# A change to a kernel

A Trainium2 kernel in Tile for eight cores. Each change is traced through the code before it is run; then its result is given, and at the end why.

## The inputs

From the reference program:

~~~python
kernel_name = 'mk_macaron_d1_jaxref_r8_c119d0'
~~~

The reference program's inputs, by name, type and shape, before any split over the cores:

~~~text
L0_attn_hidden_states: bfloat16 [4, 512, 256]
L0_attn_wq_a: bfloat16 [256, 64]
L0_attn_q_a_norm_w: bfloat16 [64]
L0_attn_wq_b: bfloat16 [64, 2048]
L0_attn_wkv_a: bfloat16 [256, 128]
L0_attn_kv_a_norm_w: bfloat16 [64]
L0_attn_wkv_b: bfloat16 [64, 2048]
L0_attn_wo: bfloat16 [1024, 256]
L0_ffn_gate_kernel: bfloat16 [256, 8]
L0_ffn_w0_kernel: bfloat16 [8, 256, 512]
L0_ffn_w1_kernel: bfloat16 [8, 256, 512]
L0_ffn_wo_kernel: bfloat16 [8, 512, 256]
~~~

## The kernel

This version passes the check below. Parts that the changes do not touch are left out, as marked.

~~~python
import contextlib
import functools
import math
import ml_dtypes
import numpy as np
import concourse.bass as bass
from concourse import mybir
from concourse.libnrt import (
    PhysicalAddress,
    get_dma_mask_from_physical,
    logical_to_physical_core_id,
)
P = 128
BF = mybir.dt.bfloat16
F32 = mybir.dt.float32
I32 = mybir.dt.int32
ACT = mybir.ActivationFunctionType
ALU = mybir.AluOpType
NE, EMB, MLP, NH, T = 8, 256, 512, 16, 256
NP = NH // 2
SCALE = 128 ** -0.5
KVW = 512 + 130
CAP = 64
CAP1 = 56
ALL = [list(range(8))]
EXPSET = "natural_log_exp_and_others"
def input_shard_spec():
    return {"L0_attn_hidden_states": (("core_a", "core_b"), "hbm", None)}
def _rope_tables():
    dim, seq, base, factor, orig = 64, 512, 10000.0, 40.0, 512
    def mscale(scale, m):
        return 1.0 if scale <= 1 else 0.1 * m * math.log(scale) + 1.0
# ... lines 33 to 35 left out
    def corr(n):
        return dim * math.log(orig / (n * 2 * math.pi)) / (2 * math.log(base))
# ... lines 38 to 49 left out
def _phys(logical, node):
    return logical_to_physical_core_id(logical, node, trn_type="TRN2")
def kernel(tc, ins, outs):
    nc = tc.nc
    V, S, G, PE, SP = nc.vector, nc.scalar, nc.gpsimd, nc.tensor, nc.sync
    ET = mybir.EngineType
# ... lines 56 to 74 left out
    with (
        tc.sbuf_pool(name="w", bufs=1) as wp,
        tc.sbuf_pool(name="a", bufs=1) as ap_,
        tc.sbuf_pool(name="wk", bufs=4) as wk,
        tc.psum_pool(name="ps", bufs=4) as ps,
        tc.psum_pool(name="pm", bufs=4) as pm,
        contextlib.ExitStack() as stack,
    ):
        peer = ap_.tile([P, KVW], BF, name="peer")
        gat = ap_.tile([P, 8, 2, EMB], BF, name="gat")
        dwarm = wp.tile([P, 512], BF, name="dwarm")
        V.memset(dwarm[:], 0.0)
        V.memset(gat[:, 0:5], 0.0)
        G.memset(gat[:, 5:8], 0.0)
        cc = stack.enter_context(tc.collective(replica_groups=ALL, shared_outs=[peer[:], gat[:]], sems=3))
        rv_kv, rv_o0, rv_o1 = cc.sems
        stack.enter_context(tc.manual_schedule(engines={ET.PE, ET.Activation, ET.DVE, ET.Pool}))
        x_sb = ap_.tile([P, 2, EMB], BF, name="x_sb")
        cst = wp.tile([P, 320], BF, name="cst")
        idb, tri, iota = cst[:, 0:128], cst[:, 128:256], cst[:, 256:320]
        SP.dma_start(out=x_sb[:, 0, :], in_=x_in[0, 0:P])
        wg16 = wp.tile([P, 2, NE], BF, name="wg16")
        S.dma_start(out=x_sb[:, 1, :], in_=x_in[0, P:T])
        S.dma_start(out=cst[:], in_=cst_d[:, :])
        wgf = wp.tile([P, 2, 2, NE], F32, name="wgf")
        ones = wp.tile([P, P], BF, name="ones")
        idf = wp.tile([P, P], F32, name="idf")
        G.memset(ones[:], 1.0)
        w0 = [wp.tile([P, 2, MLP], BF, name=f"w0_{e}") for e in range(NE)]
        w1 = [wp.tile([P, 2, MLP], BF, name=f"w1_{e}") for e in range(NE)]
        wo = [wp.tile([P, 4, EMB], BF, name=f"wo_{e}") for e in range(NE)]
        def load_expert(e, out_proj=True):
            SP.dma_start(out=w0[e][:], in_=ins["L0_ffn_w0_kernel"][e].rearrange("(k p) m -> p k m", p=P))
            SP.dma_start(out=w1[e][:], in_=ins["L0_ffn_w1_kernel"][e].rearrange("(k p) m -> p k m", p=P))
            if out_proj:
                load_out(e)
        def load_out(e):
            SP.dma_start(out=wo[e][:], in_=ins["L0_ffn_wo_kernel"][e].rearrange("(k p) m -> p k m", p=P))
        wqn = wp.tile([64, NH, 64], BF, name="wqn")
        WA = wp.tile([P, 4, 4, 64], BF, name="WA")
        wkn = wp.tile([64, NH, 64], BF, name="wkn")
        wvn = wp.tile([64, NH, 64], BF, name="wvn")
        wao = wp.tile([P, NP, EMB], BF, name="wao")
        wa = wp.tile([P, 2, 192], BF, name="wa")
        wac = wp.tile([P, 2, 256], BF, name="wac")
        nw = wp.tile([P, 2], BF, name="nw")
        ktab = wp.tile([P, 2, 2, 64], F32, name="ktab")
        qtab = wp.tile([P, 3, T], F32, name="qtab")
        SP.dma_start(out=wg16[:], in_=ins["L0_ffn_gate_kernel"].rearrange("(k p) e -> p k e", p=P))
        load_expert(0)
        load_expert(1)
        half = SP.partition_id() % 2
        for e in range(2, NE):
            load_expert(e, e < 6)
# ... lines 129 to 131 left out
        wkvb = ins["L0_attn_wkv_b"].rearrange("r (h d) -> r h d", h=NH)
        SP.dma_start(out=wa[:, :, 0:64], in_=ins["L0_attn_wq_a"].rearrange("(k p) n -> p k n", p=P))
        SP.dma_start(out=wa[:, :, 64:192], in_=ins["L0_attn_wkv_a"].rearrange("(k p) n -> p k n", p=P))
        SP.dma_start(out=wqn[:], in_=wqb[:, :, 0:64])
        SP.dma_start(out=wkn[:], in_=wkvb[:, :, 0:64])
        SP.dma_start(out=ktab[:], in_=ktab_d[bass.ds(half, 1)].rearrange("o p t c d -> (o p) t c d"))
        for p in range(2):
            SP.dma_start(out=nw[64 * p:64 * p + 64, 0:1], in_=ins["L0_attn_q_a_norm_w"][:].unsqueeze(1))
            SP.dma_start(out=nw[64 * p:64 * p + 64, 1:2], in_=ins["L0_attn_kv_a_norm_w"][:].unsqueeze(1))
        wqb2 = wqb[:, :, 64:128].rearrange("r (g p j) d -> p r g j d", p=2, j=2)
        for p in range(2):
            for j in range(2):
                SP.dma_start(out=WA[64 * p:64 * p + 64, :, 3 * j, :], in_=wqb2[p, :, :, j, :])
        SP.dma_start(out=wvn[:], in_=wkvb[:, :, 64:128])
        SP.dma_start(out=qtab[:], in_=qtab_d[bass.ds(half, 1)].rearrange("o p c d -> (o p) c d"))
        SP.dma_start(out=wao[:], in_=ins["L0_attn_wo"].rearrange("(q r) n -> r q n", r=P))
        mhalf = wp.tile([P, 2], F32, name="mhalf")
        eps5 = wp.tile([P, 1], F32, name="eps5")
        nmu = wp.tile([P, 2], F32, name="nmu")
        dum = wp.tile([P, 8], F32, name="dum")
        kc = wp.tile([P, 2], BF, name="kc")
# ... lines 153 to 155 left out
        V.memset(dum[:], 0.0)
        def table(func, dep):
            S.activation(out=dum[0:1, 0:1], in_=dep, func=func)
        def rsqrt_pool(dst, var, eps):
            ve = wk.tile(list(var.shape), F32, name="ve")
            V.tensor_scalar(out=ve[:], in0=var, scalar1=eps, scalar2=None, op0=ALU.add)
            G.tensor_tensor(out=dst, in0=ve[:], in1=mhalf[:, 0:var.shape[1]], op=ALU.pow)
        def rsqrt_act(dst, var, eps):
            ln = wk.tile(list(var.shape), F32, name="lnv")
            S.activation(out=ln[:], in_=var, func=ACT.Ln, bias=eps[:])
            S.activation(out=dst, in_=ln[:], func=ACT.Exp, scale=-0.5)
        def warm(n, cols=512):
            t = ps.tile([P, 512], F32, name="h")
            for _ in range(n):
                PE.matmul(out=t[:, 0:cols], lhsT=dwarm[:, 0:128], rhs=dwarm[:, 0:cols], start=True, stop=True)
        def ln_stats(src):
            st = wk.tile([P, 6], F32, name="bnst")
            mv = wk.tile([P, 2], F32, name="mv")
            V.bn_stats(out=st[:], in_=src)
            V.bn_aggr(out=mv[:], in_=st[:])
            return mv
        fsl = ap_.tile([P, 2, T], BF, name="fsl")
        fit = ap_.tile([P, 4, T], BF, name="fit")
        fs = ap_.tile([P, 32], F32, name="fs")
        class Ffn:
            def __init__(self, src, tag, final):
                self.src, self.tag, self.final = src, tag, final
                self.acc = [src[:, t, :] for t in range(2)]
                def pair(shape, dt, name):
                    return [ap_.tile(shape, dt, name=f"{name}{tag}{t}") for t in range(2)]
                self.xTT = ap_.tile([P, 2, 2, P], BF, name="xT" + tag)
# ... lines 187 to 197 left out
                self.itp = [ap_.tile([P, 4, P], BF, name=f"it{tag}{e}") if e else None for e in range(4 if tag == "a" else NE)]
                if tag == "a":
                    self.itp[0] = ap_.tile([P, 4, P], BF, name="ita0")
                    for it in self.itp:
                        G.memset(it[:].rearrange("p m (a c) -> p m a c", a=2)[:, :, :, CAP1:CAP], 0.0)
                self.yp[0] = [wk.tile([P, EMB], BF, name=f"yp{t}") for t in range(2)]
                for t in range(2):
                    G.memset(self.yp[0][t][64 * t:64 * t + 64], 0.0)
            def stats(self, t):
                mv = ln_stats(self.src[:, t, :])
                rstd = wk.tile([P, 2], F32, name="rstd")
                rsqrt_pool(rstd[:, 0:1], mv[:, 1:2], 1e-5)
                self.mv[t] = mv, rstd
            def rhalf(self, t):
                rstd = self.mv[t][1]
                G.tensor_scalar(out=rstd[:, 1:2], in0=rstd[:, 0:1], scalar1=-0.5, scalar2=None, op0=ALU.mult)
            def norm(self, t):
                mv, rstd = self.mv[t]
                V.tensor_scalar(out=self.xh[t][:], in0=self.src[:, t, :], scalar1=mv[:, 0:1], scalar2=rstd[:, 0:1],
                                op0=ALU.subtract, op1=ALU.mult)
            def flip(self, t, cp=None, big=False):
                pT = ps.tile([P, 2, P], BF, name="h") if big else pm.tile([P, 2, P], BF, name="m")
                for k in range(2):
                    PE.transpose(out=pT[:, k, :], in_=self.xh[t][:, k * P:(k + 1) * P], identity=idb)
                (cp or V.tensor_copy)(out=self.xT[t], in_=pT[:])
            def gate_t(self, t, cp):
                pT = pm.tile([P, 2, P], self.src.dtype, name="m")
                for k in range(2):
                    PE.transpose(out=pT[:, k, :], in_=self.src[:, t, k * P:(k + 1) * P], identity=idb if self.src.dtype == BF else idf[:])
                cp(out=self.gT[t][:], in_=pT[:])
            def gate_mm(self, t):
                lgp = self.gt[t] = pm.tile([P, NE], F32, name="m")
                for k in range(2):
                    PE.matmul(out=lgp[:], lhsT=self.gT[t][:, k, :], rhs=wgf[:, t, k, :], start=(k == 0), stop=(k == 1))
            def gate_a(self, t):
                m8 = wk.tile([P, 8], F32, name="m8")
                V.max(out=m8[:], in_=self.gt[t][:])
                self.gt[t] = self.gt[t], m8
            def gate_b(self, t, th=True):
                lg, m8 = self.gt[t]
                V.tensor_scalar(out=self.mkb[t][:], in0=lg[:], scalar1=m8[:, 1:2], scalar2=0.25, op0=ALU.is_ge, op1=ALU.mult)
                self.lgm = getattr(self, "lgm", {})
                lgs = wk.tile([P, NE], F32, name="lgs")
                V.tensor_copy(out=lgs[:], in_=lg[:])
                self.lgm[t] = lgs, m8
                if th:
                    self.gate_th(t)
            def gate_th(self, t):
                lg, m8 = self.lgm[t]
                rstd = self.mv[t][1]
                nb = wk.tile([P, 1], F32, name="nb")
                V.tensor_scalar(out=nb[:], in0=m8[:, 0:1], scalar1=m8[:, 1:2], scalar2=rstd[:, 1:2], op0=ALU.add, op1=ALU.mult)
                self.th[t] = wk.tile([P, NE], F32, name="th")
                S.activation(out=self.th[t][:], in_=lg[:], func=ACT.Tanh, bias=nb[:], scale=rstd[:, 0:1])
            def gate_p(self, t):
                pos = pm.tile([P, NE], F32, name="m")
                PE.matmul(out=pos[:], lhsT=tri, rhs=self.mkb[t][:], start=True, stop=True)
                self.gt[t] = pos
            def gate_c(self, t):
                pos = self.gt[t]
                pm_ = wk.tile([P, NE], BF, name="posm")
                V.scalar_tensor_tensor(out=pm_[:], in0=self.mkb[t][:], scalar=-128.0, in1=pos[:], op0=ALU.mult, op1=ALU.add)
                self.gt[t] = pm_
            def gate_w(self, t):
                V.scalar_tensor_tensor(out=self.cw[t][:], in0=self.th[t][:], scalar=1.0, in1=self.mkb[t][:], op0=ALU.add, op1=ALU.mult)
            def gate_d(self, t):
                V.tensor_tensor(out=self.oh[t][:], in0=iota.unsqueeze(1).to_broadcast([P, NE, CAP]),
                                in1=self.gt[t][:].unsqueeze(2).to_broadcast([P, NE, CAP]), op=ALU.is_equal)
            def gate_e(self, t):
                G.tensor_tensor(out=self.ohw[t][:], in0=self.oh[t][:],
                                in1=self.cw[t][:].unsqueeze(2).to_broadcast([P, NE, CAP]), op=ALU.mult)
            def flip_oh(self, t):
                pT = pm.tile([P, 4, P], BF, name="m")
                for p in range(4):
                    PE.transpose(out=pT[:, p, :], in_=self.ohw[t][:, 2 * p:2 * p + 2, :].rearrange("p a b -> p (a b)"), identity=idb)
                V.tensor_copy(out=self.ohwT[t][:], in_=pT[:])
            def _hid(self, key, e, rhs, mid=None):
                for w, wt in enumerate((w0[e], w1[e])):
                    hp = ps.tile([P, 4, P], F32, name="h")
                    for m in range(4):
                        for k in range(2):
                            PE.matmul(out=hp[:, m, :], lhsT=wt[:, k, m * P:(m + 1) * P], rhs=rhs(k),
                                      start=(k == 0), stop=(k == 1))
                    if w == 0:
                        sl = self.sl = wk.tile([P, 4, P], BF, name="sl")
                        S.activation(out=sl[:], in_=hp[:], func=ACT.Silu)
                        if mid is not None:
                            mid()
                self.h1[key] = hp, sl
            def hid_part(self, hp, wt, t, ms):
                for m in ms:
                    for k in range(2):
                        PE.matmul(out=hp[:, m, :], lhsT=wt[:, k, m * P:(m + 1) * P], rhs=self.xT[t][:, k, :],
                                  start=(k == 0), stop=(k == 1))
            def hid(self, e, t, mid=None):
                self._hid((e, t), e, lambda k: self.xT[t][:, k, :], mid)
            def mul(self, *key):
                hp, sl = self.h1.pop(key)
                it = self.its[key] = wk.tile([P, 4, P], BF, name="it")
                V.tensor_tensor(out=it[:], in0=hp[:], in1=sl[:], op=ALU.mult)
            def proj(self, *key):
                it = self.its.pop(key)
                if key not in self.ys:
                    self.ys[key] = pm.tile([P, EMB], F32, name="m")
                y = self.ys[key]
                for m in range(4):
                    PE.matmul(out=y[:], lhsT=it[:, m, :], rhs=wo[key[0]][:, m, :], start=(m == 0), stop=(m == 3))
            def add(self, e, t):
                y = self.ys.pop((e, t))
                dst = wk.tile([P, EMB], F32, name="accs")
                col = e ^ t
                V.scalar_tensor_tensor(out=dst[:], in0=y[:], scalar=self.cw[t][:, col:col + 1], in1=self.acc[t],
                                       op0=ALU.mult, op1=ALU.add)
                self.acc[t] = dst[:]
            def gather(self, p):
                xg = pm.tile([P, 2, 2, P], F32, name="m")
                first = 1 if p == 0 else 0
                for t in range(2):
                    for k in range(2):
                        for i in range(first, 2):
                            off = (i ^ t) * CAP
                            PE.matmul(out=xg[:, i, k, off:off + CAP1], lhsT=self.xh[t][:, k * P:(k + 1) * P],
                                      rhs=self.oh[t][:, 2 * p + (i ^ t), 0:CAP1], start=True, stop=True)
                x = self.xg[p] = wk.tile([P, 2, 2, P], BF, name="xgs")
                v = [a[:].rearrange("p i k (h c) -> p (i k) h c", c=CAP)[:, 2 * first:4, :, 0:CAP1] for a in (x, xg)]
                S.copy(out=v[0], in_=v[1])
            def shid(self, e):
                p, i = e // 2, e % 2
                def cut(a):
                    return a.rearrange("p (h c) -> p h c", c=CAP)[:, :, 0:CAP1]
                for w, wt in enumerate((w0[e], w1[e])):
                    hp = ps.tile([P, 4, P], F32, name="h")
                    for m in range(4):
                        for k in range(2):
                            PE.matmul(out=cut(hp[:, m, :]), lhsT=wt[:, k, m * P:(m + 1) * P], rhs=cut(self.xg[p][:, i, k, :]),
                                      start=(k == 0), stop=(k == 1))
                    if w == 0:
                        sl = wk.tile([P, 4, P], BF, name="sl")
                        S.activation(out=self.cut4(sl), in_=self.cut4(hp), func=ACT.Silu)
                self.h1[e,] = hp, sl
            def cut4(self, a):
                return a[:].rearrange("p m (h c) -> p (m h) c", c=CAP)[:, :, 0:CAP1]
            def smul(self, e):
                hp, sl = self.h1.pop((e,))
                it = self.its[e,] = self.itp[e % 4]
                V.tensor_tensor(out=self.cut4(it), in0=self.cut4(hp), in1=self.cut4(sl), op=ALU.mult)
            def gatherh(self, p, t):
                xg = pm.tile([P, 2, 2, CAP], F32, name="m")
                first = 1 if p == 0 else 0
                for k in range(2):
                    for i in range(first, 2):
                        PE.matmul(out=xg[:, i, k, :], lhsT=self.xh[t][:, k * P:(k + 1) * P],
                                  rhs=self.oh[t][:, 2 * p + (i ^ t), :], start=True, stop=True)
                x = self.xg[p, t] = wk.tile([P, 2, 2, CAP], BF, name="xgh")
                S.copy(out=x[:, first:2], in_=xg[:, first:2])
            def flowh(self, e, t):
                p, i = e // 2, e % 2
                hp = ps.tile([P, 2, 4, CAP], F32, name="h")
                for w, wt in enumerate((w0[e], w1[e])):
                    for m in range(4):
                        for k in range(2):
                            PE.matmul(out=hp[:, w, m, :], lhsT=wt[:, k, m * P:(m + 1) * P], rhs=self.xg[p, t][:, i, k, :],
                                      start=(k == 0), stop=(k == 1))
                sl = wk.tile([P, 4, CAP], BF, name="slh")
                S.activation(out=sl[:], in_=hp[:, 0], func=ACT.Silu)
                self.h1[e, t, "h"] = hp, sl
            def mulh(self, e, t):
                hp, sl = self.h1.pop((e, t, "h"))
                if (e,) not in self.its:
                    self.its[e,] = self.itp[e]
                off = (e % 2 ^ t) * CAP
                V.tensor_tensor(out=self.its[e,][:, :, off:off + CAP], in0=hp[:, 1], in1=sl[:], op=ALU.mult)
            def yout(self, e, cps=None):
                p, i = e // 2, e % 2
                y = self.ys.pop((e,))
                if i == 0:
                    self.yp[p] = [wk.tile([P, EMB], BF, name=f"yp{t}") for t in range(2)]
                yp = self.yp[p]
                cp = S.copy if self.tag == "b" else V.tensor_copy
                c0, c1 = cps or (cp, cp)
                c0(out=yp[1 - i][64:128], in_=y[64:128])
                c1(out=yp[i][0:64], in_=y[0:64])
            def scatter(self, p, ts=(0, 1)):
                if p == 0 and len(ts) == 2:
                    sx = pm.tile([P, 2, EMB], F32, name="m")
                    self.sx = [sx[:, t, :] for t in range(2)]
                elif p == 0:
                    self.sx[ts[0]] = pm.tile([P, EMB], F32, name="m")[:]
                for t in ts:
                    PE.matmul(out=self.sx[t], lhsT=self.ohwT[t][:, p, :], rhs=self.yp[p][t][:],
                              start=(p == 0 and t == ts[0]), stop=(p == 3), skip_group_check=True)
            def finish(self, t):
                V.tensor_tensor(out=self.final[:, t, :], in0=self.sx[t], in1=self.acc[t], op=ALU.add)
            def flag(self, bad=None):
                fl = pm.tile([1, 48], F32, name="m")
                n = 14
                for lo, t, c0, c1 in ((0, 0, 1, 8), (7, 1, 2, 8), (13, 1, 0, 1)):
                    PE.matmul(out=fl[:, lo:lo + c1 - c0], lhsT=kc[:, 0:1], rhs=self.mkb[t][:, c0:c1], start=True, stop=True)
                if bad is not None:
                    n = 46
                    PE.matmul(out=fl[:, 14:46], lhsT=kc[:, 1:2], rhs=bad, start=True, stop=True)
                fi = ap_.tile([1, 1], I32, name="flag" + self.tag)
                V.tensor_reduce(out=fi[:], in_=fl[:, 0:n], axis=mybir.AxisListType.X, op=ALU.max)
                return fi
            def dense(self, experts, clear, hp=None):
                hp = hp or [[ps.tile([P, 2, T], F32, name="h") for _ in range(2)] for _ in range(2)]
                for e in experts:
                    for w, wt in enumerate((w0[e], w1[e])):
                        for m in range(4):
                            for k in range(2):
                                PE.matmul(out=hp[m // 2][w][:, m % 2, :].rearrange("p (t c) -> p t c", t=2),
                                          lhsT=wt[:, k, m * P:(m + 1) * P], rhs=self.xTT[:, :, k, :], start=(k == 0), stop=(k == 1))
                    for j in range(2):
                        S.activation(out=fsl[:], in_=hp[j][0][:], func=ACT.Silu)
                        V.tensor_tensor(out=fit[:, 2 * j:2 * j + 2, :], in0=hp[j][1][:], in1=fsl[:], op=ALU.mult)
                    for t in range(2):
                        y = hp[t][0][:, 0, :]
                        for m in range(4):
                            PE.matmul(out=y, lhsT=fit[:, m, t * P:(t + 1) * P], rhs=wo[e][:, m, :], start=(m == 0), stop=(m == 3))
# ... lines 417 to 423 left out
            def regate(self, t, tp, lgt):
                lg, gp = lgt[:, 0, 0:NE], lgt[:, 1, :].rearrange("p (k c) -> p k c", k=2)
                V.bn_stats(out=fs[:, 0:6], in_=self.src[:, t, :])
                V.bn_aggr(out=fs[:, 6:8], in_=fs[:, 0:6])
                S.activation(out=fs[:, 9:10], in_=fs[:, 7:8], func=ACT.Ln, bias=eps5[:])
                S.activation(out=fs[:, 8:9], in_=fs[:, 9:10], func=ACT.Exp, scale=-0.5)
                V.tensor_scalar(out=self.xh[t][:], in0=self.src[:, t, :], scalar1=fs[:, 6:7], scalar2=fs[:, 8:9], op0=ALU.subtract, op1=ALU.mult)
                for k in range(2):
# ... lines 432 to 440 left out
                V.tensor_scalar(out=fs[:, 0:1], in0=fs[:, 0:1], scalar1=fs[:, 8:9], scalar2=None, op0=ALU.mult)
                S.activation(out=fs[:, 24:32], in_=lg, func=ACT.Tanh, bias=fs[:, 0:1], scale=fs[:, 8:9])
                V.scalar_tensor_tensor(out=self.cw[t][:], in0=fs[:, 24:32], scalar=1.0, in1=self.mkb[t][:], op0=ALU.add, op1=ALU.mult)
                V.tensor_copy(out=self.acc[t], in_=self.src[:, t, :])
            def sum_sx(self, t):
                dst = wk.tile([P, EMB], F32, name="accs")
                V.tensor_tensor(out=dst[:], in0=self.sx[t], in1=self.acc[t], op=ALU.add)
                self.acc[t] = dst[:]
            def add_fin(self, e, t):
                col = e ^ t
                V.scalar_tensor_tensor(out=self.final[:, t, :], in0=self.ys.pop((e, t))[:], scalar=self.cw[t][:, col:col + 1],
                                       in1=self.acc[t], op0=ALU.mult, op1=ALU.add)
            def sparse(self, hooks):
                def flow(e):
                    self.shid(e)
                    self.smul(e)
                def down(e):
                    self.proj(e)
                    self.yout(e)
                def hook(k):
                    for fn in hooks.get(k, ()):
                        fn()
# ... lines 463 to 487 left out
        qsc = wp.tile([P, 1], F32, name="qsc")
        ksc = wp.tile([P, 2], F32, name="ksc")
        vsc = wp.tile([P, 1], F32, name="vsc")
        WB = wp.tile([P, 4, 2, 64], BF, name="WB")
        WkBD = wp.tile([P, NP, 128], BF, name="WkBD")
        WvBD = wp.tile([P, NP, 128], BF, name="WvBD")
        WqT = wp.tile([P, NP, 64], BF, name="WqT")
        Wvo = wp.tile([P, NP, EMB], BF, name="Wvo")
        def prep_pool():
            G.memset(eps5[:], 1e-5)
            for t in range(2):
                G.tensor_scalar(out=nmu[:, t:t + 1], in0=f1.mv[t][0][:, 0:1], scalar1=-1.0, scalar2=None, op0=ALU.mult)
            G.memset(WkBD[:], 0.0)
            G.memset(WvBD[:], 0.0)
            G.memset(ksc[:], 1.0)
        def prep_sc():
            G.tensor_scalar(out=qsc[:], in0=nw[:, 0:1], scalar1=8.0 * SCALE, scalar2=None, op0=ALU.mult)
            G.tensor_scalar(out=vsc[:], in0=nw[:, 1:2], scalar1=8.0, scalar2=None, op0=ALU.mult)
            G.tensor_scalar(out=ksc[64:128, 0:1], in0=nw[64:128, 1:2], scalar1=8.0, scalar2=None, op0=ALU.mult)
            G.tensor_scalar(out=ksc[0:64, 1:2], in0=nw[0:64, 1:2], scalar1=8.0, scalar2=None, op0=ALU.mult)
        def sum_wa():
            ws = pm.tile([P, 192], F32, name="m")
            for k in range(2):
                PE.matmul(out=ws[:], lhsT=ones[:], rhs=wa[:, k, :], start=(k == 0), stop=(k == 1))
            return ws
        def prep_wa(ws):
            V.scalar_tensor_tensor(out=wac[:, :, 0:192], in0=ws[:].unsqueeze(1).to_broadcast([P, 2, 192]), scalar=-1.0 / EMB,
                                   in1=wa[:], op0=ALU.mult, op1=ALU.add)
            raw = wac[:, :, 128:192].rearrange("p k (j o) -> p k j o", o=2)
            rot = wac[:, :, 192:256].rearrange("p k (j o) -> p k j o", o=2)
            G.tensor_scalar(out=rot[:, :, :, 0], in0=raw[:, :, :, 1], scalar1=-1.0, scalar2=None, op0=ALU.mult)
            G.tensor_copy(out=rot[:, :, :, 1], in_=raw[:, :, :, 0])
        def prep_wb(h0, h1):
            for h in range(2):
                qpe = WA[:, h0:h1, 3 * h, :].rearrange("r g (j o) -> r g j o", o=2)
                wb = WB[:, h0:h1, h, :].rearrange("r g (j o) -> r g j o", o=2)
                G.tensor_scalar(out=wb[:, :, :, 0], in0=qpe[:, :, :, 1], scalar1=-1.0, scalar2=None, op0=ALU.mult)
                G.tensor_copy(out=wb[:, :, :, 1], in_=qpe[:, :, :, 0])
        def prep_flip(src):
            tq = pm.tile([P, NP, 64], BF, name="m") if src is wqn else ps.tile([P, NP, 64], BF, name="h")
            for q in range(NP):
                PE.transpose(out=tq[:, q, :], in_=src[:, 2 * q:2 * q + 2, :].rearrange("r h d -> r (h d)"), identity=idb[0:64, 0:64])
            return tq
        def prep_bd(tq, dst, swap, cps):
            cps[0](out=dst[0:64, :, swap:swap + 64], in_=tq[0:64])
            cps[1](out=dst[64:128, :, 64 - swap:128 - swap], in_=tq[64:128])
        wsp = {}
        def prep_ws(g, evac=True):
            mp = wsp[g] = ps.tile([64, 4, 128], F32, name="h")
            for q in range(4):
                PE.matmul(out=mp[:, q, :], lhsT=WqT[:, g * 4 + q, :], rhs=WkBD[:, g * 4 + q, :], start=True, stop=True)
            if evac:
                WSc(g)
        def WSc(g):
            mp = wsp[g][:].rearrange("r (a p) n -> r a p n", p=2)
            for p in range(2):
                S.copy(out=WA[64 * p:64 * p + 64, g * 2:g * 2 + 2, 1:3, :].rearrange("r g b c -> r g (b c)"), in_=mp[:, :, p, :])
        def prep_wvo(g, act):
            vp = ps.tile([P, 2, EMB], F32, name="h")
            for q in range(2):
                PE.matmul(out=vp[:, q, :], lhsT=WvBD[:, g * 2 + q, :], rhs=wao[:, g * 2 + q, :], start=True, stop=True)
            if act:
                S.activation(out=Wvo[:, g * 2:g * 2 + 2, :], in_=vp[:], func=ACT.Copy, scale=vsc[:])
            else:
                V.tensor_scalar(out=Wvo[:, g * 2:g * 2 + 2, :], in0=vp[:], scalar1=vsc[:], scalar2=None, op0=ALU.mult)
        table(ACT.Silu, dum[0:1, 1:2])
        x1 = ap_.tile([P, 2, EMB], F32, name="x1")
        f1 = Ffn(x_sb, "a", x1)
# ... lines 556 to 559 left out
        f1.rhalf(1)
        f1.gate_t(0, S.copy)
        f1.gate_t(1, S.copy)
        wsum = pm.tile([P, NE], F32, name="m")
        for k in range(2):
            PE.matmul(out=wsum[:], lhsT=ones[:], rhs=wg16[:, k, :], start=(k == 0), stop=(k == 1))
        f1.norm(0)
        V.scalar_tensor_tensor(out=wgf[:, 0], in0=wsum[:].unsqueeze(1).to_broadcast([P, 2, NE]), scalar=-1.0 / EMB, in1=wg16[:],
                               op0=ALU.mult, op1=ALU.add)
# ... lines 569 to 571 left out
        warm(1)
        f1.flip(0, S.copy)
        f1.norm(1)
        f1.gate_mm(0)
        f1.flip(1, S.copy)
        f1.gate_mm(1)
        f1.gate_a(0)
# ... lines 579 to 597 left out
        x2T = ap_.tile([P, 2, 2, P], BF, name="x2T")
        mine = ap_.tile([P, KVW], BF, name="mine")
        cm = mine[:, 512:642].rearrange("p (t c) -> p t c", t=2)
        keyT = mine[:, 0:512].rearrange("p (h k) -> p h k", h=2)
        qcp = ap_.tile([P, 2, 2, 64], BF, name="qcp")
        kcat = ap_.tile([P, 2, 192], BF, name="kcat")
        kAB = ap_.tile([P, 2, 2, 64], F32, name="kAB")
        qlT = ap_.tile([P, 2, P], BF, name="qlT")
        ssq = ap_.tile([P, 2, 2], F32, name="ssq")
        rst = ap_.tile([P, 2, 2], F32, name="rst")
        junk = ap_.tile([P, 2, 2, 64], F32, name="junk")
        xc = ap_.tile([P, 2, EMB], BF, name="xc")
        lats, latp, st2, lnv = {}, {}, {}, {}
        G.memset(cm[:, :, 64:65], 1.0)
        ve2 = ap_.tile([P, 2], F32, name="ve2")
        rs2 = ap_.tile([P, 2], F32, name="rs2")
        epq = ap_.tile([P, 2], F32, name="epq")
        def lat_aggr(t):
            mv = wk.tile([P, 2], F32, name="mv")
            V.bn_aggr(out=mv[:], in_=st2[t][:])
            V.tensor_scalar(out=ve2[:, t:t + 1], in0=mv[:, 1:2], scalar1=1e-5, scalar2=None, op0=ALU.add)
        def lat_rs():
            G.tensor_tensor(out=rs2[:], in0=ve2[:], in1=mhalf[:], op=ALU.pow)
            V.tensor_scalar(out=epq[:], in0=ve2[:], scalar1=64e-6, scalar2=None, op0=ALU.mult)
        def lat_center(t):
            S.activation(out=xc[:, t, :], in_=x1[:, t, :], func=ACT.Identity, bias=nmu[:, t:t + 1])
        def lat_stats(t):
            st2[t] = wk.tile([P, 6], F32, name="bnst")
            V.bn_stats(out=st2[t][:], in_=x1[:, t, :])
        def lat_flip(t, cp):
            pT = pm.tile([P, 2, P], BF, name="m")
            for k in range(2):
                PE.transpose(out=pT[:, k, :], in_=xc[:, t, k * P:(k + 1) * P], identity=idb)
            cp(out=x2T[:, t], in_=pT[:])
        def lat_mm(t):
            lq = lats[t] = pm.tile([P, P], F32, name="m")
            lp = latp[t] = ps.tile([P, 2, 64], F32, name="h")
            for k in range(2):
                PE.matmul(out=lq[:], lhsT=x2T[:, t, k, :], rhs=wac[:, k, 0:128], start=(k == 0), stop=(k == 1))
            for k in range(2):
                PE.matmul(out=lp[:].rearrange("p c d -> p (c d)"), lhsT=x2T[:, t, k, :], rhs=wac[:, k, 128:256], start=(k == 0), stop=(k == 1))
        def lat_sq(t):
            for i in range(2):
                S.activation(out=junk[:, t, i], in_=lats[t][:, i * 64:i * 64 + 64], func=ACT.Square, accum_out=ssq[:, t, i:i + 1])
        def lat_ln(t):
            lnv[t] = wk.tile([P, 2], F32, name="lnv")
            S.activation(out=lnv[t][:], in_=ssq[:, t, :], func=ACT.Ln, bias=epq[:, t:t + 1])
        def lat_exp(t):
            S.activation(out=rst[:, t, :], in_=lnv[t][:], func=ACT.Exp, scale=-0.5)
        def lat_pe(t):
            V.scalar_tensor_tensor(out=kAB[:, t], in0=latp[t][:], scalar=rs2[:, t:t + 1], in1=ktab[:, t], op0=ALU.mult, op1=ALU.mult)
        def lat_pa(t):
            V.tensor_tensor(out=kcat[:, t, :].rearrange("p (a d) -> p a d", d=64)[:, 0:3:2, :],
                            in0=kAB[:, t, 0:1, :].to_broadcast([P, 2, 64]), in1=kAB[:, t, 1:2, :].to_broadcast([P, 2, 64]), op=ALU.add)
        def lat_scale_q(t):
            V.tensor_scalar(out=qcp[:, t], in0=lats[t][:, 0:64].unsqueeze(1).to_broadcast([P, 2, 64]), scalar1=rst[:, t, 0:1], scalar2=None, op0=ALU.mult)
        def lat_scale_k(t):
            V.tensor_scalar(out=kcat[:, t, 64:128], in0=lats[t][:, 64:128], scalar1=rst[:, t, 1:2], scalar2=None, op0=ALU.mult)
        def lat_cm(t):
            G.tensor_copy(out=cm[:, t, 0:64], in_=kcat[:, t, 64:128])
        def lat_k(t, act):
            kT = pm.tile([P, 2, P], BF, name="m")
            PE.transpose(out=kT[:, 0, :], in_=kcat[:, t, 0:128], identity=idb)
            PE.transpose(out=kT[:, 1, :], in_=kcat[:, t, 64:192], identity=idb)
            for h in range(2):
                dst = keyT[:, h, t * P:(t + 1) * P]
                if act:
                    S.activation(out=dst, in_=kT[:, h, :], func=ACT.Copy, scale=ksc[:, h:h + 1])
                else:
                    V.tensor_scalar(out=dst, in0=kT[:, h, :], scalar1=ksc[:, h:h + 1], scalar2=None, op0=ALU.mult)
        def lat_q(t):
            qT = pm.tile([P, P], BF, name="m")
            PE.transpose(out=qT[:], in_=qcp[:, t].rearrange("p a d -> p (a d)"), identity=idb)
            S.activation(out=qlT[:, t, :], in_=qT[:], func=ACT.Copy, scale=qsc[:])
        def guard1():
            rv1 = nc.values_load(fl1[0:1, 0:1], engines=[ET.PE, ET.Activation, ET.DVE])
            for lo, hi in ((1, 5), (5, 8)):
                with tc.If(rv1 > CAP1, preferred_fallthrough_block=False):
                    f1.dense(range(lo, hi), hi == 8)
                    S.preload_act_table_set(EXPSET)
        fl = {}
        def flips(**kw):
            for k, w in kw.items():
                fl[k] = prep_flip(w)
        hooks1 = {
# ... lines 683 to 690 left out
        wsm = sum_wa()
        f1.yout(6, (S.copy, S.copy))
        f1.yout(7, (S.copy, S.copy))
        prep_wa(wsm)
        warm(4)
        flips(q=wqn)
        f1.scatter(3)
        guard1()
        S.copy(out=WqT[:], in_=fl["q"][:])
        f1.finish(0)
        f1.finish(1)
# ... lines 702 to 706 left out
        qt = ap_.tile([P, 2, 2, NP, P], BF, name="qt")
        ex = {}
        ctxT = [ap_.tile([P, NP, P], BF, name=f"ctxT{t}") for t in range(2)]
        rcs = ap_.tile([P, 8, 4], F32, name="rcs")
        rcl = ap_.tile([P, 32], F32, name="rcl")
        bad = ap_.tile([P, 32], BF, name="bad")
        x2 = ap_.tile([P, 2, EMB], F32, name="x2")
        ctxn = {}
        def qprep(u, add_eng):
            t, g = u // 4, u % 4
            rb = [pm.tile([P, 3, P], F32, name="m") for _ in range(2)]
            wa4 = WA[:, g].rearrange("r b c -> r (b c)")
            for i, w in enumerate((wa4[:, 0:128], wa4[:, 128:256], WB[:, g].rearrange("r h c -> r (h c)"))):
                for p in range(2):
                    lo = 64 * p
                    PE.matmul(out=rb[p][:, i, :], lhsT=w[lo:lo + 64], rhs=qlT[lo:lo + 64, t, :], start=True, stop=True)
            ts = slice(t * P, (t + 1) * P)
            tb = wk.tile([P, 2, P], BF, name="tb")
            for p in range(2):
                V.tensor_tensor(out=tb[:, p], in0=rb[p][:, 2, :], in1=qtab[:, 2, ts], op=ALU.mult)
                V.tensor_tensor(out=qt[:, t, :, 2 * g + p, :], in0=rb[p][:, 0:2, :], in1=qtab[:, 0:2, ts], op=ALU.mult)
            gs = slice(2 * g, 2 * g + 2)
            for h in range(2):
                hs = slice(64 * h, 64 * h + 64)
                add_eng.tensor_tensor(out=qt[hs, t, h, gs, :], in0=qt[hs, t, h, gs, :], in1=tb[hs], op=ALU.add)
        def score(u, s, kv):
            t, g = u // 4, u % 4
            x = ex[u, s] = wk.tile([P, 2, 2, 2, P], BF, name=f"ex{s}")
            for kt in range(2):
                sc = ps.tile([P, 2, 2, P], F32, name="h")
                for h in range(2):
                    PE.matmul(out=sc[:, h], lhsT=kv[:, h * T + kt * P:h * T + (kt + 1) * P],
                              rhs=qt[:, t, h, 2 * g:2 * g + 2, :], start=True, stop=True)
                S.activation(out=x[:, kt], in_=sc[:], func=ACT.Exp)
        def ctx(u):
            cx = pm.tile([P, 2, 2, 65], F32, name="m")
# ... lines 743 to 751 left out
            cn = ctxn[u] = wk.tile([P, 2, 2, 64], BF, name="ctxn")
            V.tensor_tensor(out=cn[:], in0=cx[:, :, :, 0:64], in1=rc.to_broadcast([P, 2, 2, 64]), op=ALU.mult)
        def flipc(u, cp=V.tensor_copy, big=False):
            t, g = u // 4, u % 4
            cT = ps.tile([P, 2, P], BF, name="h") if big else pm.tile([P, 2, P], BF, name="m")
            for p in range(2):
                PE.transpose(out=cT[:, p, :], in_=ctxn[u][:, p].rearrange("p h d -> p (h d)"), identity=idb)
            cp(out=ctxT[t][:, 2 * g:2 * g + 2, :], in_=cT[:])
        aos = {}
        def wvo(t, g0, g1):
            if g0 == 0:
                aos[t] = ps.tile([P, EMB], F32, name="h") if t else pm.tile([P, EMB], F32, name="m")
            for q in range(2 * g0, 2 * g1):
                PE.matmul(out=aos[t][:], lhsT=ctxT[t][:, q, :], rhs=Wvo[:, q, :], start=(q == 0), stop=(q == NP - 1))
            if g1 == 4:
                V.tensor_tensor(out=x2[:, t, :], in0=aos[t][:], in1=x1[:, t, :], op=ALU.add)
        def exact_attention(sc, tp):
            fx = fsl[:].rearrange("p a (b c) -> p (a b) c", c=P)
            fxT = fit[:, 0:2, :].rearrange("p a (b c) -> p (a b) c", c=P)
            fc = ap_.tile([P, 2, 64], BF, name="fc")
            fm = ap_.tile([P, 2], F32, name="fm")
            for t in range(2):
                for q in range(NP):
                    for h in range(2):
                        for i, kv in enumerate((mine, peer)):
                            PE.matmul(out=sc[:, i, :], lhsT=qt[:, t, h, q, :], rhs=kv[:, h * T:(h + 1) * T], start=True, stop=True)
                        V.tensor_reduce(out=fm[:, 0:1], in_=sc[:], axis=mybir.AxisListType.XY, op=ALU.max)
                        V.tensor_scalar(out=fm[:, 0:1], in0=fm[:, 0:1], scalar1=-1.0, scalar2=None, op0=ALU.mult)
                        S.activation(out=fx, in_=sc[:].rearrange("p a b -> p (a b)").rearrange("p (j k) -> p j k", k=P),
                                     func=ACT.Exp, bias=fm[:, 0:1])
                        for j in range(4):
                            PE.transpose(out=tp[:, j, :], in_=fx[:, j, :], identity=idb)
                        V.tensor_copy(out=fxT, in_=tp[:])
                        for j in range(4):
                            c0 = 512 + (j % 2) * 65
                            PE.matmul(out=sc[:, 0, 0:65], lhsT=fxT[:, j, :], rhs=(mine, peer)[j // 2][:, c0:c0 + 65],
                                      start=(j == 0), stop=(j == 3))
                        V.reciprocal(out=fm[:, 1:2], in_=sc[:, 0, 64:65])
                        V.tensor_scalar(out=fc[:, h, :], in0=sc[:, 0, 0:64], scalar1=fm[:, 1:2], scalar2=None, op0=ALU.mult)
                    PE.transpose(out=tp[:, 0, :], in_=fc[:].rearrange("p h d -> p (h d)"), identity=idb)
                    V.tensor_copy(out=ctxT[t][:, q, :], in_=tp[:, 0, :])
                for q in range(NP):
                    PE.matmul(out=sc[:, 1, :], lhsT=ctxT[t][:, q, :], rhs=Wvo[:, q, :], start=(q == 0), stop=(q == NP - 1))
                V.tensor_tensor(out=x2[:, t, :], in0=sc[:, 1, :], in1=x1[:, t, :], op=ALU.add)
        lat_flip(0, S.copy)
        lat_aggr(0)
        lat_aggr(1)
        lat_rs()
        prep_wb(0, 1)
        lat_flip(1, V.tensor_copy)
        warm(2)
        prep_bd(fl["k"], WkBD, 0, (S.copy, V.tensor_copy))
        lat_mm(0)
        lat_mm(1)
        warm(1)
        prep_ws(0, False)
        prep_sc()
        prep_wb(1, 4)
        lat_sq(0)
        lat_sq(1)
        lat_pe(0)
        lat_pa(0)
        lat_ln(0)
        lat_ln(1)
        lat_exp(0)
        lat_exp(1)
        lat_pe(1)
        WSc(0)
        flips(v=wvn)
        warm(2)
        lat_scale_q(0)
        lat_scale_k(0)
        lat_pa(1)
        lat_scale_k(1)
        lat_q(0)
        lat_k(0, False)
        qprep(0, V)
        prep_bd(fl["v"], WvBD, 0, (S.copy, S.copy))
        lat_k(1, True)
        prep_ws(1)
        lat_cm(0)
        lat_cm(1)
        for arm in tc.SwitchCoreId([ET.Pool], n=512):
            lg_ = arm.logical
            r = lg_ % 8
            dst = _phys(lg_ - r + (r ^ 1), arm.node_id_4)
            pa = PhysicalAddress.from_phys(dst, node_id=arm.node_id_4)
            mask = get_dma_mask_from_physical(int(arm) % 128, dst)
            cc.remote_dma(peer[:], mine[:], remote_sem=rv_kv, pid=pa.pnc, routing_id=arm.pa.rid, dma_engine_mask=mask)
        cc.wait_inc(rv_kv, 16, acquire=[peer[:]])
        qprep(1, V)
        score(0, 0, mine)
        qprep(2, V)
        prep_wvo(0, True)
        score(1, 0, mine)
        lat_scale_q(1)
        score(0, 1, peer)
        qprep(3, G)
        fin = gat[:, 0]
        f2 = Ffn(x2, "b", fin)
        for u in range(1, 8):
            if u + 1 < 8:
                score(u + 1, 0, mine)
            if u == 1:
                lat_q(1)
            if u <= 3:
                prep_wvo(u, False)
            if u == 6:
                wvo(0, 3, 4)
                f2.stats(0)
                f2.rhalf(0)
            if u < 7:
                ctx(u - 1)
            score(u, 1, peer)
            if u == 7:
                table(ACT.Silu, ex[7, 1][0:1, 1, 0, 0, 0:1])
                f2.norm(0)
                ctx(6)
            if u + 3 < 8:
                qprep(u + 3, G)
            if u == 7:
                f2.gate_mm(0)
                f2.gate_a(0)
                f2.gate_b(0, False)
                ctx(7)
                wvo(1, 0, 1)
                flipc(5, S.copy, True)
                f2.flip(0, None, True)
                flipc(6, S.copy, True)
            elif u >= 2:
                flipc(u - 2)
            if u == 5:
                wvo(0, 0, 3)
            if u == 6:
                f2.gate_t(0, V.tensor_copy)
        f2.gate_p(0)
        f2.gate_c(0)
        wvo(1, 1, 2)
        flipc(7)
        f2.gate_d(0)
        f2.hid(0, 0, mid=lambda: (wvo(1, 2, 4), f2.gatherh(0, 0), f2.gatherh(1, 0)))
        f2.stats(1)
        f2.rhalf(1)
        f2.gate_t(1, S.copy)
        f2.flowh(1, 0)
        f2.mul(0, 0)
        f2.gate_mm(1)
        f2.gate_th(0)
        f2.gate_a(1)
        f2.gate_b(1, False)
        f2.flowh(2, 0)
        f2.mulh(1, 0)
        f2.gate_w(0)
        f2.gate_e(0)
        f2.gate_p(1)
        f2.gatherh(2, 0)
        f2.gate_c(1)
        f2.norm(1)
        f2.flowh(3, 0)
        f2.mulh(2, 0)
        f2.gate_d(1)
        f2.proj(0, 0)
        f2.gatherh(3, 0)
        f2.mulh(3, 0)
        f2.flowh(4, 0)
        f2.gatherh(0, 1)
        f2.gatherh(1, 1)
        f2.flowh(5, 0)
        f2.mulh(4, 0)
        f2.flowh(1, 1)
        f2.mulh(5, 0)
        f2.flip_oh(0)
        f2.flowh(6, 0)
        f2.mulh(1, 1)
        f2.gate_th(1)
        f2.gatherh(2, 1)
        f2.flowh(2, 1)
        f2.proj(1)
        f2.yout(1)
        f2.mulh(6, 0)
        f2.gate_w(1)
        f2.gate_e(1)
        f2.flowh(7, 0)
        f2.mulh(2, 1)
        f2.flip(1)
        f2.flowh(3, 1)
        f2.mulh(7, 0)
        f2.proj(2)
        f2.mulh(3, 1)
        f2.yout(2)
        f2.add(0, 0)
        rflat = rcs[:].rearrange("p a b -> p (a b)")
        G.tensor_scalar(out=rcl[:], in0=rflat, scalar1=1e-20, scalar2=1e20, op0=ALU.max, op1=ALU.min)
        V.tensor_tensor(out=bad[:], in0=rcl[:], in1=rflat, op=ALU.not_equal)
        f2.flip_oh(1)
        f2.flowh(4, 1)
        f2.proj(3)
        f2.mulh(4, 1)
        f2.yout(3)
        f2.gatherh(3, 1)
        f2.flowh(5, 1)
        fl2 = f2.flag(bad[:])
        f2.scatter(0, (0,))
        f2.proj(4)
        f2.mulh(5, 1)
        f2.yout(4)
        f2.flowh(6, 1)
        rv2 = nc.values_load(fl2[0:1, 0:1], engines=[ET.PE, ET.Activation, ET.DVE])
        f2.scatter(1, (0,))
        f2.proj(5)
        f2.mulh(6, 1)
        f2.yout(5)
        f2.flowh(7, 1)
        f2.proj(6)
        f2.mulh(7, 1)
        f2.scatter(2, (0,))
        f2.yout(6)
        hp0 = ps.tile([P, 4, P], F32, name="h")
        f2.hid_part(hp0, w0[0], 1, range(4))
        f2.proj(7)
        y7 = f2.ys[7,]
        f2.yout(7, (S.copy, V.tensor_copy))
        sl01 = wk.tile([P, 4, P], BF, name="sl")
        S.activation(out=sl01[:], in_=hp0[:], func=ACT.Silu)
        hps = [ps.tile([P, 4, P], F32, name="h") for _ in range(2)]
        for k in range(2):
            f2.hid_part(hps[k], w1[0], 1, range(2 * k, 2 * k + 2))
        f2.scatter(3, (0,))
        for p in range(3):
            f2.scatter(p, (1,))
        y01 = f2.ys[0, 1] = y7
        it01 = wk.tile([P, 4, P], BF, name="it")
        accs = list(f2.acc)
        V.tensor_tensor(out=it01[:, 0:2], in0=hps[0][:, 0:2], in1=sl01[:, 0:2], op=ALU.mult)
        with tc.If(rv2 <= CAP, preferred_fallthrough_block=True) as ok:
            f2.finish(0)
            V.tensor_tensor(out=it01[:, 2:4], in0=hps[1][:, 2:4], in1=sl01[:, 2:4], op=ALU.mult)
            for m in range(4):
                if m == 2:
                    f2.scatter(3, (1,))
                PE.matmul(out=y01[:], lhsT=it01[:, m, :], rhs=wo[0][:, m, :], start=(m == 0), stop=(m == 3))
        with ok.Else():
            f2.acc = accs
            hp = [[ps.tile([P, 2, T], F32, name="h"), ps.tile([P, 2, T], F32, name="h")],
                  [ps.tile([P, 2, T], F32, name="h"), pm.tile([P, 2, T], F32, name="m")]]
            sc = hp[0][0]
            tp = pm.tile([P, 4, P], BF, name="m")
            exact_attention(sc, tp)
            f2.regate(0, tp, sc)
            f2.regate(1, tp, sc)
            f2.dense(range(NE), False, hp)
            V.tensor_copy(out=fin[:, 0, :], in_=f2.acc[0])
            V.memset(f2.sx[1], 0.0)
            V.memset(y01[:], 0.0)
        f2.sum_sx(1)
        f2.add_fin(0, 1)
        for arm in tc.SwitchCoreId([ET.Pool], n=512):
            lg_ = arm.logical
            r = lg_ % 8
            if r == 0:
                n_in = 0
                for o in range(1, 8):
                    src = _phys(lg_ + o, arm.node_id_4)
                    n_in += get_dma_mask_from_physical(src, int(arm) % 128).bit_count()
                cc.wait_inc(rv_o0, n_in, acquire=[gat[:, :, 0, :]])
                cc.wait_inc(rv_o1, n_in, acquire=[gat[:, :, 1, :]])
                continue
            dst = _phys(lg_ - r, arm.node_id_4)
            pa = PhysicalAddress.from_phys(dst, node_id=arm.node_id_4)
            mask = get_dma_mask_from_physical(int(arm) % 128, dst)
            for t, sem in ((0, rv_o0), (1, rv_o1)):
                cc.remote_dma(gat[:, r, t, :], fin[:, t, :], remote_sem=sem, pid=pa.pnc, routing_id=arm.pa.rid, dma_engine_mask=mask)
        ov = out.rearrange("b (h t p) e -> p (b h) t e", h=2, p=P)
        SP.dma_start(out=ov[:, :, 0], in_=gat[:, :, 0, :])
        S.dma_start(out=ov[:, :, 1], in_=gat[:, :, 1, :])
~~~

## The check

Each version is built for the chip and then run in the instruction-level simulator with its race detector on. The run must end, and the outputs must be finite and agree with the reference within bounds. A version can fail by a data race, a semaphore race, a deadlock, NaN or inf, wrong values, a read of memory that it has not written, or a refusal by the build. The simulator fills memory that was never written with NaN and refuses most reads of bytes that still belong to an earlier tile. Tile gives a tile its slot at its first write; tiles of one tag take their slots in the order in which the code first writes them, while other ready work may be reordered; a deadlock over slots is found when the kernel is built. The race detector takes semaphore waits and drains, with what follows from them, as order. Queue order serves between TensorE's matmuls and transposes, except in the row-tile case below; on another engine it does not order a compute instruction's write after an earlier compute instruction's read, whatever the distance. It also counts as data races, when nothing orders them, two engines on one PSUM bank and 32-partition quadrant, reads included; two matmuls from different row tiles of one tiling mode into one bank and quadrant; and two Pool instructions in which different Q7 cores both read or both write the same 16 partitions, the cores being counted from each operand's start partition. A wait on an engine's compute instruction covers its earlier compute instructions. Most reads of SBUF or PSUM bytes last written under another tensor's name are refused, padding included.

## Change 1, to the kernel above

~~~diff
--- before.py
+++ after.py
@@ -970,9 +970,11 @@
         f2.hid_part(hp0, w0[0], 1, range(4))
         f2.proj(7)
         y7 = f2.ys[7,]
-        f2.yout(7, (S.copy, V.tensor_copy))
         sl01 = wk.tile([P, 4, P], BF, name="sl")
-        S.activation(out=sl01[:], in_=hp0[:], func=ACT.Silu)
+        def silu01(**kw):
+            S.activation(out=sl01[:], in_=hp0[:], func=ACT.Silu)
+            S.copy(**kw)
+        f2.yout(7, (S.copy, silu01))
         hps = [ps.tile([P, 4, P], F32, name="h") for _ in range(2)]
         for k in range(2):
             f2.hid_part(hps[k], w1[0], 1, range(2 * k, 2 * k + 2))
@@ -982,18 +984,19 @@
         y01 = f2.ys[0, 1] = y7
         it01 = wk.tile([P, 4, P], BF, name="it")
         accs = list(f2.acc)
-        V.tensor_tensor(out=it01[:, 0:2], in0=hps[0][:, 0:2], in1=sl01[:, 0:2], op=ALU.mult)
         with tc.If(rv2 <= CAP, preferred_fallthrough_block=True) as ok:
             f2.finish(0)
-            V.tensor_tensor(out=it01[:, 2:4], in0=hps[1][:, 2:4], in1=sl01[:, 2:4], op=ALU.mult)
+            for k in range(2):
+                ms = slice(2 * k, 2 * k + 2)
+                V.tensor_tensor(out=it01[:, ms], in0=hps[k][:, ms], in1=sl01[:, ms], op=ALU.mult)
             for m in range(4):
                 if m == 2:
                     f2.scatter(3, (1,))
                 PE.matmul(out=y01[:], lhsT=it01[:, m, :], rhs=wo[0][:, m, :], start=(m == 0), stop=(m == 3))
         with ok.Else():
             f2.acc = accs
-            hp = [[ps.tile([P, 2, T], F32, name="h"), ps.tile([P, 2, T], F32, name="h")],
-                  [ps.tile([P, 2, T], F32, name="h"), pm.tile([P, 2, T], F32, name="m")]]
+            hp = [[h[:].rearrange("p (a b) c -> p a (b c)", b=2) for h in hps],
+                  [ps.tile([P, 2, T], F32, name="h"), ps.tile([P, 2, T], F32, name="h")]]
             sc = hp[0][0]
             tp = pm.tile([P, 4, P], BF, name="m")
             exact_attention(sc, tp)
@@ -1005,6 +1008,9 @@
             V.memset(y01[:], 0.0)
         f2.sum_sx(1)
         f2.add_fin(0, 1)
+        ov = out.rearrange("b (h t p) e -> p (b h) t e", h=2, p=P)
+        SP.dma_start(out=ov[:, 0, 0], in_=fin[:, 0, :])
+        S.dma_start(out=ov[:, 0, 1], in_=fin[:, 1, :])
         for arm in tc.SwitchCoreId([ET.Pool], n=512):
             lg_ = arm.logical
             r = lg_ % 8
@@ -1021,6 +1027,5 @@
             mask = get_dma_mask_from_physical(int(arm) % 128, dst)
             for t, sem in ((0, rv_o0), (1, rv_o1)):
                 cc.remote_dma(gat[:, r, t, :], fin[:, t, :], remote_sem=sem, pid=pa.pnc, routing_id=arm.pa.rid, dma_engine_mask=mask)
-        ov = out.rearrange("b (h t p) e -> p (b h) t e", h=2, p=P)
-        SP.dma_start(out=ov[:, :, 0], in_=gat[:, :, 0, :])
-        S.dma_start(out=ov[:, :, 1], in_=gat[:, :, 1, :])
+        SP.dma_start(out=ov[:, 1:8, 0], in_=gat[:, 1:8, 0, :])
+        S.dma_start(out=ov[:, 1:8, 1], in_=gat[:, 1:8, 1, :])
~~~

### Trace

1. Hunks in order.
- Hunk 1: the DVE half of `f2.yout(7, ...)` becomes `silu01`, which runs the Silu of `hp0` into `sl01` and then `S.copy(**kw)`. It touches `hp0` and `y7` (PSUM), `sl01` (tag "sl") and `yp[3]`.
- Hunk 2a: the early multiply into `it01[:, 0:2]` leaves the space before the If. Both halves now sit inside the If, after `f2.finish(0)`.
- Hunk 2b: in the Else, `hp[0]` becomes two views of the `hps` tiles, and `hp[1]` becomes two new "h" tiles. The "m" tile is gone.
- Hunk 3: `ov` is built earlier. Two DMAs store `fin[:, 0, :]` and `fin[:, 1, :]` to `ov[:, 0, t]` before the Pool switch.
- Hunk 4: the final stores shrink to index 1:8 of `ov` and `gat`.

2. Hunk 1, values. For e=7, p=3 and i=1. `c0(out=yp[1 - i][64:128], in_=y[64:128])` writes `yp[0][64:128]`, and `c1(out=yp[i][0:64], in_=y[0:64])` writes `yp[1][0:64]`. `yout` passes `out` and `in_` by keyword, so `silu01(**kw)` receives exactly those. ACT order is copy, Silu, copy. `yout(6, ...)` supplied `yp[1][64:128]` and `yp[0][0:64]`, so all 128 rows of both tiles are written before `scatter(3, (0,))` and `scatter(3, (1,))` read them. `sl01` exists before the call that runs the closure, and `hp0` was filled by `hid_part(hp0, w0[0], 1, range(4))`, all four m. Copy and Silu raise no missing-function problem: the Trainium skill's ScalarE page says copy is in every table set. ScalarE may read PSUM at partitions 0 to 63 and write bf16 to SBUF.

3. Does the later copy of `y7[0:64]` meet another engine on that bank? `y01 = f2.ys[0, 1] = y7` reuses the tile. Its next access in the If is the PE matmul with `start=(m == 0)`. That is a write after ACT's read of the same tile, so a dependency is tracked and a wait on ACT is placed. In the Else the next access is `V.memset(y01[:], 0.0)`, also tracked. The matmuls between go to the `hps` and `sx` tiles, which are other banks. No PE work needed by Silu waits for the copy, so no cycle arises: Silu needs only `hp0`, and the last copy needs only `proj(7)`. Both precede on PE.

4. Slots of tag "h", four of them. First writes in order: `flowh(5,1)`, `flowh(6,1)`, `flowh(7,1)`, `hp0`, `hps[0]`, `hps[1]`. Call the first four slots a, b, c, d. `hps[0]` takes a, freed by `mulh(5, 1)`, and `hps[1]` takes b, freed by `mulh(6, 1)`. Both multiplies are written earlier than the PE work that needs the slots. In the Else, two new tiles need c and d. Slot c is freed by `mulh(7, 1)` and d by the Silu of `hp0`, both before the If. `hps` stays live in a and b through the Else. That makes four live tiles in four slots, none waiting for something later. The old Else asked for three new ones.

5. Tag "m", four slots. Live around the If are `sx[0]`, `sx[1]` and `y7`. The Else now takes one, `tp`, where it took two. Three plus one is four even if `sx[0]` were still held. Demand drops.

6. `it01` is now first written inside the If and never in the Else. Does a slot taken inside a branch break the build? Tag "it" is used by `mul` for key (0,0) of f2, whose reader `proj(0, 0)` is long past, and by f1's earlier use of `mul`, whose readers also precede. At least one of four slots is free. First writes inside a branch already occur on printed lines: the Else tiles, and `f1.dense` inside `guard1`. The only reader of `it01` is the PE matmul in the same If block, after both multiplies. No read occurs outside the block.

7. If body by hand. k=0: `it01[:, 0:2] = hps[0][:, 0:2] * sl01[:, 0:2]`. `hid_part(hps[k], w1[0], 1, range(2 * k, 2 * k + 2))` wrote m=0,1 of `hps[0]` there. k=1: columns 2:4 from `hps[1]`, m=2,3. So only written halves are read. Each operation has one PSUM input and one SBUF input, which the Trainium skill's PSUM page allows for VectorE (one PSUM tensor at most). PE for m=0 to 3 reads `it01[:, m, :]` after its write. Same arithmetic, only later on DVE.

8. Else views. A `hps` tile [128, 4, 128] F32 through `"p (a b) c -> p a (b c)"` with b=2 gives [128, 2, 256], the shape `ps.tile([P, 2, T])` had, contiguous over one 2 KiB bank. Uses: `sc[:, i, :]` is [128, 256]; `sc[:].rearrange("p a b -> p (a b)")` gives 512; `sc[:, 0, 0:65]` is a slice; `regate` takes `lgt[:, 0, 0:NE]`; `dense` takes `hp[m // 2][w][:, m % 2, :]`. An access pattern accepts all of these, as `fin = gat[:, 0]` sliced by `fin[:, t, :]` shows.

9. Is stale or never-written PSUM read there? `hps[0][:, 2:4]` was never written by `hid_part`. `exact_attention` first runs matmuls with `start=True` into `sc[:, 0, :]` and `sc[:, 1, :]`, covering all 512 columns, before the `tensor_reduce`. In `dense`, the printed loop fills m=0..3 for both w before reading. The rest of `dense` and `regate` is partly left out; no printed line reads `hp` before writing it. The tile name is unchanged, so the earlier write does not belong to another tensor. PE rewriting `hps` follows PE's own writes, and the Trainium skill's TensorE page says matmuls start and complete in program order.

10. Does DVE's read of `hps` in the If hurt the PE write in the Else? The two blocks are exclusive. The same two-branch shape already holds for `sx[1]` and `y01`: PE in the If, `V.memset` in the Else.

11. Early stores. `ov` is [128, 8, 2, 256]. `ov[:, 0, 0]` is [128, 256] and `fin[:, 0, :]` is [128, 256], BF as `gat` was. `fin[:, 0, :]` is written by `finish(0)` or by the Else's `tensor_copy`; `fin[:, 1, :]` by `add_fin(0, 1)`, printed just before. Both DMAs therefore wait on DVE. The memset `V.memset(gat[:, 0:5], 0.0)` is older than those writes on the same engine.

12. Remote traffic against these reads. On core 0, sender r writes `gat[:, r, t, :]`, r = 1 to 7, at byte 1024·r + 512·t within a partition. The early stores read bytes 0 to 1023. No byte is shared. On other cores nothing arrives in `gat`, and `remote_dma` only reads `fin`, alongside another read.

13. `cc.wait_inc(rv_o0, n_in, acquire=[gat[:, :, 0, :]])` names `gat[:, 0, 0, :]` too, which an SP DMA now reads. If the acquire counts as a write, Pool waits for that DMA first. That DMA depends only on DVE, so there is no cycle, and `n_in` is untouched. The remote senders do not depend on core 0's wait. `rv_o0` and `rv_o1` keep their increments and waits.

14. Last stores. `gat[:, 1:8, t, :]` is [128, 7, 256] against `ov[:, 1:8, t]`, the same shape. They follow the acquires as the full stores did. The union with index 0 covers all eight rows, and the DRAM regions are disjoint, so completion order among the four DMAs is immaterial. On cores with r ≠ 0, index 0 holds their `fin` and 1:8 the memset zeros, the same bytes as before.

15. Weighing. No fault was found. The riskiest access is the early read of `gat[:, 0]`, a shared output, before the acquire that spans it. It closes on `cc.remote_dma(gat[:, r, t, :], ...)`, where `continue` keeps r = 0 from sending, so index 0 is never a remote target. Next is the Else's reuse of `hps`, closed by the four-slot count. The forecast is a pass.

Verdict before the run: it passes the check (chance of passing: 83 in 100).

### Result

The version passed the check.

## Why change 1 passed

A near version deadlocked:

~~~text
concourse.bass_interp.DeadlockException: Deadlock detected!
Tile h_2672 (needed by I-3288, InstMatmult from kernel.py::408) is waiting for a slot of tag 'h' (without tag= or offset=, a tile's tag is its name) of pool 'ps' (bufs=4); all of that tag's slots are held by h_2646, h_2647, h_2671, h_2673.
If the tiles on a line above must be live at the same time, raise bufs= for their tag or give some of them another tag.
Core 0, ins I-3289, InstMatmult from kernel.py::408 deadlocked waiting for instruction I-3288, InstMatmult from kernel.py::408 to start in instruction I-3289
[cut]
~~~

From that version to this one:

~~~diff
--- before.py
+++ after.py
@@ -996,6 +996,6 @@
         with ok.Else():
             f2.acc = accs
-            hp = [[ps.tile([P, 2, T], F32, name="h"), ps.tile([P, 2, T], F32, name="h")],
-                  [ps.tile([P, 2, T], F32, name="h"), pm.tile([P, 2, T], F32, name="m")]]
+            hp = [[h[:].rearrange("p (a b) c -> p a (b c)", b=2) for h in hps],
+                  [ps.tile([P, 2, T], F32, name="h"), ps.tile([P, 2, T], F32, name="h")]]
             sc = hp[0][0]
             tp = pm.tile([P, 4, P], BF, name="m")
~~~

The place that could most easily have broken is tag `h` of pool `ps`, four slots, in the Else. The change moves the last printed read of `hps[0]` into the If beside that of `hps[1]`, so both tiles stay held while the Else runs. The line that keeps this right is `hp = [[h[:].rearrange("p (a b) c -> p a (b c)", b=2) for h in hps],`: it reuses the two held tiles and takes two new ones, four in all.

The near version still asked the Else for three new `h` tiles, so five were wanted. Its message lists h_2646 and h_2647 as held (by their order likely the `hps` pair), with h_2671 and h_2673. The waiting tile, h_2672, fits `hp[0][1]`, because `dense` writes `hp[0][0]` and `hp[1][0]` at w=0 and `hp[0][1]` only at w=1.

In the kernel before the change, the multiply reading `hps[0]` stood ahead of the If, so only `hps[1]` was held and three new tiles fitted. The deciding rule, that live tiles of one tag may not exceed `bufs=4`, comes from the message and the code. The early stores are sound too: index 0 of `gat` is never a remote target.

On a chip. No chip run of this version is shown, and a pass in the simulator leaves that open.

The trace in hindsight. The forecast was right. Step 4 decided it: "four live tiles in four slots", which recounts as two `hps` plus two new. Step 13 has one false statement, put conditionally: "Pool waits for that DMA first". `cc.wait_inc` by default executes nothing and holds no engine; later reads and writes of the acquired `gat` slices wait for the count, and the early store of index 0 precedes that. Its finding stands. Step 6 leans on "f1's earlier use of `mul`", which rests on lines left out; step 9 names its own left-out lines in `dense` and `regate`. The pass settles, for the build, the doubt on `it01` first written inside a branch. The unwritten halves of `hps` are used only in the Else, and nothing shown says that the run took that arm, so there step 9's argument from the code, `start=True` matmuls over all 512 columns before the first read, is what stands.

To carry over. When a read of a pool tile that is first written before an If moves into one arm of it, count that tile as held in the other arm, and add the tiles of the same tag that the other arm first writes and that must be live at the same time, against `bufs`.
